# A change to a kernel

A Trainium2 kernel in raw Bass. Each change is traced through the code before it is run; then its result is given, and at the end why.

## The inputs

The reference program's inputs, by name, type and shape:

~~~text
x: float32 [4, 512, 512]
ctx_512: float32 [4, 512, 128]
L0_attn_Wq: float32 [512, 512]
L0_attn_Wk: float32 [512, 512]
L0_attn_Wv: float32 [512, 512]
L0_attn_Wo: float32 [512, 512]
L0_attn_gate: float32 [1, 16, 1, 1]
L0_xattn_Wq: float32 [128, 128]
L0_xattn_Wk: float32 [128, 128]
L0_xattn_gamma_raw: float32 []
L0_ffn_w_cls: float32 [64, 512]
L0_ffn_bias: float32 [64]
L0_ffn_w_gate_up: float32 [32, 512, 512]
L0_ffn_w_down: float32 [32, 256, 512]
L1_attn_w_q: float32 [512, 512]
L1_attn_w_k: float32 [512, 512]
L1_attn_w_v: float32 [512, 512]
L1_attn_w_o: float32 [512, 512]
L1_xattn_Wq: float32 [512, 512]
L1_xattn_Wkv_expand: float32 [1024, 128]
L1_xattn_Wout: float32 [512, 512]
L1_ffn_W1: float32 [2048, 512]
L1_ffn_W2: float32 [512, 2048]
L1_ffn_W3: float32 [2048, 512]
~~~

## The kernel

This version passes the check below. Parts that the changes do not touch are left out, as marked.

~~~python
from contextlib import ExitStack, contextmanager
from dataclasses import dataclass
import concourse.bass as bass
from concourse import mybir
ALU = mybir.AluOpType
ACT = mybir.ActivationFunctionType
AX = mybir.AxisListType
F32 = mybir.dt.float32
F32R = mybir.dt.float32r
BF16 = mybir.dt.bfloat16
I32 = mybir.dt.int32
U32 = mybir.dt.uint32
P = 128
B, S, D = 4, 512, 512
T = B * S
NT = S // P
NC = D // P
H, HD = 16, 32
HID = 2048
HC = P // HD
L = 128
EPS = 1e-5
# ... lines 23 to 48 left out
def constants(nc, env):
    with semaphores(nc) as take, ExitStack() as ctx:
# ... lines 51 to 55 left out
        def _(pool):
            pool.memset(ident[:], 0.0).then_inc(done, 1)
            pool.memset(env.minus_half[:], -0.5).then_inc(done, 1)
            pool.memset(env.blockmask[:], 1.0).then_inc(done, 1)
            pool.wait_ge(done, 3)
            mask = env.blockmask[:].rearrange("p (h w) -> p h w", w=HD + 1)
            pool.affine_select(out=mask, in_=mask, compare_op=ALU.is_ge, fill=0.0, base=0,
                               pattern=[[-HD, HC], [0, HD + 1]], channel_multiplier=1).then_inc(done, 1)
            pool.wait_ge(done, 4)
            pool.affine_select(out=mask, in_=mask, compare_op=ALU.is_ge, fill=0.0, base=HD - 1,
                               pattern=[[HD, HC], [0, HD + 1]], channel_multiplier=-1).then_inc(done, 1)
# ... lines 67 to 73 left out
def load_weights(nc, env, tag, jobs, also=None, sp_end=None, pool_aside=None, dve_aside=None):
    stages = [(n, r) for n, (w, _, _) in enumerate(jobs) for r in range(w.shape[0] // 512)]
    with semaphores(nc) as take, ExitStack() as ctx:
        sem = lambda n: take(f"{tag}_{n}")
# ... lines 78 to 84 stand in the diff
            banks += [(s, c) for c in range(jobs[n][0].shape[1] // P)]
        @block.sync
        def _(sp):
            for s, (n, r) in enumerate(stages):
                w = jobs[n][0]
                if s >= 2:
                    sp.wait_ge(turned, sum(1 for q, _ in banks if q <= s - 2))
                sp.dma_start(raw[:, s % 2, :, 0:w.shape[1]],
                             tiles(w[r * 512:(r + 1) * 512, :])).then_inc(loaded[s % 2], 16)
                if also is not None and s == 1:
                    also(sp)
            if sp_end is not None:
                sp_end(sp)
        if pool_aside is not None:
            @block.gpsimd
            def _(pool):
                pool_aside(pool)
        @block.tensor
        def _(pe):
            for u, (s, c) in enumerate(banks):
                pe.wait_ge(loaded[s % 2], 16 * (s // 2 + 1))
                if u >= 8:
                    pe.wait_ge(low_done, u - 7)
                for t in range(NT):
                    mm = pe.transpose(ps[:, u % 8, t * P:(t + 1) * P],
                                      raw[:, s % 2, t, c * P:(c + 1) * P], env.ident[:])
                mm.then_inc(turned, 1)
        @block.scalar
# ... lines 113 to 131 stand in the diff
                if dve_aside is not None:
                    dve_aside(dve, u)
class Signal:
    def __init__(self, nc, sem, per, start=None):
        self.sem, self.per, self.start = sem, per, per if start is None else start
        if self.start:
            nc.sync.sem_inc(sem, self.start)
    def wait(self, eng, b, n):
        assert self.start + n > 0
# ... lines 141 to 145 left out
def attention_layers(nc, env, tag, x_in, x_mid, x_out, wq, wk, wv, wo, routed, ctx_in, cross_wq, cross_wkv, cross_wo):
    LAYERS = 2
    ALL = LAYERS * B
    G = ALL * NC
    QUAD, PAIRS, STACKS, KROWS = HC, 2 * NT, 3, 3 * HD
    with semaphores(nc) as take, ExitStack() as ctx:
        def sb(name, shape, dtype=F32):
            return ctx.enter_context(nc.sbuf_tensor(f"{tag}_{name}", shape, dtype))
        def sem(name):
            return take(f"{tag}_{name}")
        def pair(name, shape):
            return sb(f"{name}_hi", shape, F32R), sb(f"{name}_lo", shape, F32R)
        wqT, wkT, wvT, woT = pair("wq", [P, NC, D]), pair("wk", [P, NC, D]), pair("wv", [P, NC, D]), sb("wo", [P, NC, D])
        cross_wvT, cross_wkT = [w[:, 0:1, :] for w in wvT], [w[:, 1:2, :] for w in wvT]
        XS = 2
        xs_all = sb("xs", [P, XS, NT, D])
        xs_in, ctx_loaded = [sem(f"xs_in{i}") for i in range(XS)], sem("ctx_loaded")
# ... lines 163 to 165 left out
        qk = sb("qk", [P, STACKS, 2, QUAD, S], F32R)
# ... lines 167 to 171 left out
        def xs(b):
            return xs_all[:, b % XS]
        def xs_loaded(eng, b):
            eng.wait_ge(xs_in[b % XS], 16 * (b // XS + 1))
        def load(sp, b):
            sp.dma_start(xs(b), mid_tiles[b - B] if cross(b) else x_tiles[b]).then_inc(xs_in[b % XS], 16)
# ... lines 178 to 190 left out
        stats, stat = sb("stats", [P, NT, 6]), sem("stat")
# ... lines 192 to 211 left out
        def add_rows(dve, b, j):
# ... lines 213 to 219 left out
            for k in range(GROUP):
# ... lines 221 to 223 left out
                dve.scalar_tensor_tensor(out=xs(b)[:, t, :], in0=landing(b, j, k), scalar=routed.weights[:, at:at + 1], in1=xs(b)[:, t, :],
                                         op0=ALU.mult, op1=ALU.add).then_inc(added, 1)
            if j % UNITS_T == UNITS_T - 1:
                dve.wait_ge(added, GROUP * (n + 1))
                dve.memset(add_carrier[:, n // UNITS_T:n // UNITS_T + 1], 0.0)
                dve.bn_stats(stats[:, t, :], xs(b)[:, t, :]).then_inc(stat, 1)
        def store_sum(sp, b, t):
            sp.wait_ge(added, GROUP * (UNITS_B * b + UNITS_T * (t + 1)))
            sp.dma_start(sum_rows[b, t], xs(b)[:, t, :]).then_inc(sum_out, 16)
# ... lines 233 to 250 left out
        ones = sb("ones", [P, HD])
        negmax, mrow = sb("negmax", [P, 2, NT * QUAD]), sb("mrow", [NT * QUAD, 2, P], F32R)
        mv, rstd, carrier = sb("mv", [P, NT, 2]), sb("rstd", [P, NT]), sb("carrier", [P, 1])
# ... lines 254 to 256 left out
        ps = ctx.enter_context(nc.psum_tensor(f"{tag}_ps", [P, 8, 512], F32))
# ... lines 258 to 261 left out
        STEPS = range(1 - NC, G + 2)
# ... lines 263 to 309 left out
        setup, rstd_done, xn_done = sem("setup"), sem("rstd_done"), sem("xn_done")
# ... lines 311 to 528 left out
        def _(act):
# ... lines 530 to 555 left out
            for g in STEPS:
                for s in range(PAIRS):
                    if has(g):
                        exponentials(g, s)
                    if s == 0 and has(g - 1):
# ... lines 561 to 563 left out
                        act.copy(weighed[:, 0, :], ps[:, NUM, :]).then_inc(values_out, 1)
                    if s == 1 and has(g - 1):
                        act.wait_ge(sums_done, NT * g)
                        act.copy(weighed[:, 1, :], ps[:, SUMS, :]).then_inc(sums_out, 1)
                    kind, b, u = unit(g, s)
                    if kind == "v":
                        act.wait_ge(v_ready, 2 * b + u + 1)
                        act.copy(v[:, b % 2, 2 * u:2 * u + 2, :], banks(("v", b, u))).then_inc(free(("v", b, u)), 1)
                    if kind == "x":
                        if cross(b):
                            act.wait_ge(cT_ready, b - B + 1)
                            act.copy(cT[0][:, 0, :], bank(("cT", b), 0)).then_inc(cT_hi, 1)
                        for i in range(2):
                            act.wait_ge(xT_ready, 2 * b + i + 1)
                            act.copy(xnT[0][:, 2 * i:2 * i + 2, :], banks(("xT", b, i))).then_inc(xT_hi, 1)
# ... lines 579 to 582 left out
                if has(g + 3):
                    if g + 3 >= 1:
                        act.wait_ge(stack_in[(g + 2) % STACKS], 16 * 3 * QUAD * ((g + 2) // STACKS + 1))
                    for i in range(2):
                        act.wait_ge(p_ready, 2 * (g + 3) + i + 1)
                        act.copy(part[:, 1 + i, :], bank(("p", g + 3), i)).then_inc(p_hi, 1)
        @block.vector
        def _(dve):
            def measure(b, t):
                if t == 0:
                    xs_loaded(dve, b)
                dve.bn_stats(stats[:, t, :], xs(b)[:, t, :]).then_inc(stat, 1)
            def statistics(b):
                dve.wait_ge(stat, 3 * NT * b + NT)
                dve.memset(carrier[:], 0.0)
                for t in range(NT):
                    dve.bn_aggr(mv[:, t, :], stats[:, t, :]).then_inc(stat, 1)
                dve.wait_ge(stat, 3 * NT * b + 2 * NT)
                for t in range(NT):
                    dve.tensor_scalar(mv[:, t, 1:2], mv[:, t, 1:2], EPS, None, ALU.add).then_inc(stat, 1)
            def layernorm(b):
                dve.wait_ge(rstd_done, b + 1)
                if not cross(b):
                    dve.wait_ge(sum_out, 16 * NT * (b + 1))
                for t in range(NT):
                    dve.tensor_scalar(xs(b)[:, t, :], xs(b)[:, t, :], mv[:, t, 0:1], rstd[:, t:t + 1],
                                      ALU.subtract, ALU.mult).then_inc(xn_done, 1)
            def maxima(g, s):
# ... lines 611 to 614 left out
                dve.reduce_max(negmax[:, g % 2, :].rearrange("p (j t) -> p j t", t=NT)[:, 2 * w:2 * w + 2, t], banks(("qk", g, s), 0, width(g, t)), AX.X, negate=True).then_inc(free(("qk", g, s)), 1)
            def maxima_rows(g):
# ... lines 617 to 622 left out
                dve.tensor_tensor(mrow[:, 1, :], raw, mrow[:, 0, :].bitcast(F32), ALU.subtract).then_inc(free(("mx", g)), 1)
            def low_weight(n):
                if n == 1:
# ... lines 626 to 628 left out
                    dve.tensor_tensor(wvT[1][:, 0, :], bank(("w", n), 1), wvT[0][:, 0, :].bitcast(F32), ALU.subtract).then_inc(free(("w", n)), 1)
                elif n < 3:
                    dve.wait_ge(w_hi, 1 if n == 0 else 4)
                    high, low = (w[:, :, n * P:(n + 2) * P].rearrange("p c (i e) -> p c i e", e=P) for w in wqT)
                    dve.tensor_tensor(low, banks(("w", n)).rearrange("p i (c e) -> p c i e", e=P), high.bitcast(F32), ALU.subtract
                                      ).then_inc(free(("w", n)), 1)
            def reciprocals(g, t):
                dve.wait_ge(sums_out, g + 1)
                dve.reciprocal(weighed[:, 1, t * P:(t + 1) * P], weighed[:, 1, t * P:(t + 1) * P]).then_inc(rec_done, 1)
            statistics(0)
            layernorm(0)
            dve.memset(ones[:], 1.0).then_inc(setup, 1)
            for g in STEPS:
# ... lines 642 to 644 left out
                for s in range(PAIRS):
# ... lines 646 to 656 left out
                    if kind == "o":
                        dve.wait_ge(y_ready, 2 * b + u + 1)
                        dve.wait_ge(res_in, 16 * (2 * b + u + 1))
                        dve.tensor_tensor(res[:], banks(("o", b, u)), res[:], ALU.add).then_inc(free(("o", b, u)), 1)
                    if kind == "x":
                        if cross(b):
                            dve.wait_ge(cT_hi, b - B + 1)
                            dve.tensor_tensor(cT[1][:, 0, :], bank(("cT", b), 0), cT[0][:, 0, :].bitcast(F32), ALU.subtract).then_inc(free(("cT", b)), 1)
                        for i in range(2):
                            dve.wait_ge(xT_hi, 2 * b + i + 1)
                            dve.tensor_tensor(xnT[1][:, 2 * i:2 * i + 2, :], banks(("xT", b, i)), xnT[0][:, 2 * i:2 * i + 2, :].bitcast(F32),
                                              ALU.subtract).then_inc(free(("xT", b, i)), 1)
# ... lines 669 to 672 left out
                if has(g + 3):
                    for i in range(2):
# ... lines 675 to 677 left out
                        low = dve.tensor_tensor(part[:, 3 * i, :], bank(("p", g + 3), i), part[:, 1 + i, :].bitcast(F32), ALU.subtract)
                    low.then_inc(free(("p", g + 3)), 1)
                if g < 0:
                    dve.memset(qk[KROWS:KROWS + 2, g % STACKS, 1].bitcast(F32), 1.0).then_inc(setup, 1)
# ... lines 682 to 685 left out
        def _(pool):
            def rstds(b):
                pool.wait_ge(stat, 3 * NT * (b + 1))
                pool.tensor_tensor(rstd[:], mv[:, :, 1], env.minus_half[:, 0:NT], ALU.pow).then_inc(rstd_done, 1)
# ... lines 690 to 698 left out
            for g in STEPS:
# ... lines 700 to 716 left out
                if g % NC == 0 and 1 <= g // NC + 1 < ALL:
                    rstds(g // NC + 1)
def attention_linear(nc, env, tag, x_in, x_out, wq, wk, wv, wo, gate):
    G = B * NC
    QUAD, PAIRS, STACKS, KROWS, LINS = HC, 2 * NT, 3, 3 * HD, 3
    CHUNKS = (0, 2, 1, 3)
    with semaphores(nc) as take, ExitStack() as ctx:
        def sb(name, shape, dtype=F32):
            return ctx.enter_context(nc.sbuf_tensor(f"{tag}_{name}", shape, dtype))
        def sem(name):
            return take(f"{tag}_{name}")
        def pair(name, shape):
            return sb(f"{name}_hi", shape, F32R), sb(f"{name}_lo", shape, F32R)
        wqT, wkT, wvT, woT = pair("wq", [P, NC, D]), pair("wk", [P, NC, D]), pair("wv", [P, NC, D]), sb("wo", [P, NC, D])
        v = sb("v", [P, 2, NT, D])
        xs_in = sem("xs_in")
        x_tiles = x_in.rearrange("(b t p) d -> b p t d", p=P, t=NT)
        x_rows, out_rows = (ap.rearrange("(b t p) d -> b t p d", p=P, t=NT) for ap in (x_in, x_out))
        def xs(b):
# ... lines 736 to 742 stand in the diff
        probs = sb("probs", [P, 2, QUAD, S])
        res = sb("res", [P, D])
# ... lines 745 to 747 left out
        turn1, turn2 = sb("turn1", [P, 2, S]), sb("turn2", [P, 2, S])
        lin = sb("lin", [P, LINS, S])
# ... lines 750 to 756 stand in the diff
        OUT_AT = {(0, PAIRS): 0, (1, 1): 1, (1, 3): 2, (1, 5): 3}
        VALUES_AT = {(2, 0): 0, (2, PAIRS): 1}
# ... lines 759 to 762 left out
        def out_unit(g, s):
            t, b = OUT_AT.get((g % NC, s)), g // NC - 1
            return (b, t) if t is not None and 0 <= b < B else None
        def values_unit(g, s):
            u, b = VALUES_AT.get((g % NC, s)), g // NC + 1
            return (b, u) if u is not None and 0 <= b < B else None
# ... lines 769 to 790 left out
        for g in STEPS:
            for s in range(PAIRS):
# ... lines 793 to 796 left out
                if linear_unit(g, s, 2) is not None:
                    place("m", linear_unit(g, s, 2))
                if linear_unit(g, s, 4) is not None:
# ... lines 800 to 804 left out
                if turn_unit(g, s) is not None:
# ... lines 806 to 819 left out
        def bank(key, i, lo=0, hi=512, rows=P):
            return ps[0:rows, 2 * (turn[key] % 3) + i, lo:hi]
# ... lines 822 to 828 stand in the diff
        kf_ready, kf_out, mem_ready, mem_done = sem("kf_ready"), sem("kf_out"), sem("mem_ready"), sem("mem_done")
        l_ready, l_out, l_rec, l_done = sem("l_ready"), sem("l_out"), sem("l_rec"), sem("l_done")
# ... lines 831 to 839 left out
        def _(sp):
            for dst, src in ((cosT, env.cos), (sinT, env.sin)):
                sp.dma_start(dst[:], src.rearrange("(c p) s -> p c s", p=P)).then_inc(const_in, 16)
            sp.dma_start(gate_e[:], gate.rearrange("a h b c -> (a b c h)").partition_broadcast(P)).then_inc(const_in, 16)
            def stack(g):
# ... lines 845 to 848 left out
                for r, pick in enumerate((slice(1, 3), slice(1, 4, 2), slice(0, 3, 2))):
                    for j in range(QUAD):
                        sp.dma_start(qk[r * HD:(r + 1) * HD, i, :, j, :].bitcast(F32),
                                     part[j * HD:(j + 1) * HD, pick, :].bitcast(F32)).then_inc(stack_in[i], 16)
# ... lines 853 to 880 left out
        def _(pe):
# ... lines 882 to 885 left out
            def scores_qk(g, s):
# ... lines 887 to 889 left out
                key = claim("qk", g, s)
                for i in range(2):
                    j = 2 * w + i
                    mm = pe.matmul(bank(key, i), qk[0:KROWS, g % STACKS, 0, j, t * P:(t + 1) * P], qk[0:KROWS, g % STACKS, 1, j, :],
                                   start=True, stop=True, skip_group_check=True)
                mm.then_inc(qk_ready, 1)
            def turn_maxima(g):
                wait_drained(pe, "qk", g, PAIRS - 1)
                key = claim("mx", g)
                pe.transpose(bank(key, 0, 0, P, NT * QUAD), negmax[:, g % 2, :], env.ident[:]).then_inc(mx_ready, 1)
            def scores_kq(g, s):
# ... lines 901 to 906 stand in the diff
                    mm = pe.matmul(bank(key, i), qk[0:KROWS + 2, g % STACKS, 1, j, t * P:(t + 1) * P], qk[0:KROWS + 2, g % STACKS, 0, j, :],
                                   start=True, stop=True, skip_group_check=True)
                mm.then_inc(kq_ready, 1)
            def weigh(g, t):
# ... lines 911 to 916 left out
                for j in range(QUAD):
                    mm = pe.matmul(ps[j * HD:(j + 1) * HD, NUM, :], v[:, g // NC % 2, t, at + j * HD:at + (j + 1) * HD], probs[:, t % 2, j, :],
                                   start=t == 0, stop=t == NT - 1, skip_group_check=True)
                mm.then_inc(values_done, 1)
            def add_up(g, t):
                if t == 0 and g >= 1:
                    pe.wait_ge(sums_out, g)
                for j in range(QUAD):
                    mm = pe.matmul(ps[j * HD:(j + 1) * HD, SUMS, :], ones[:], probs[:, t % 2, j, :],
# ... lines 926 to 954 left out
            def project(g):
# ... lines 956 to 958 left out
                for i, w in enumerate((wqT, wkT)):
# ... lines 960 to 962 left out
            def turn_x(b):
                for u in range(2):
                    key = claim("xT", b, u)
                    for i in range(2):
                        c = 2 * u + i
                        for t in range(NT):
                            if c == 0:
                                pe.wait_ge(xn_done, NT * b + t + 1)
                            mm = pe.transpose(bank(key, i, t * P, (t + 1) * P), xs(b)[:, t, c * P:(c + 1) * P], env.ident[:])
                    mm.then_inc(xT_ready, 1)
            def values(b, u):
                key = claim("v", b, u)
                for i in range(2):
                    t = 2 * u + i
                    for dc in range(NC):
                        mm = split_mm(pe, bank(key, i), [p[:, dc, t * P:(t + 1) * P] for p in xnT], [p[:, dc, :] for p in wvT], dc == 0, dc == NC - 1)
                mm.then_inc(v_ready, 1)
            def outputs(b, t):
                pe.wait_ge(o_done, NC * (b + 1))
                key = claim("o", b, t)
# ... lines 983 to 989 stand in the diff
                        memory(linear_unit(g, s, 3))
                    if has(g):
# ... lines 992 to 994 left out
                    if linear_unit(g, s, 2) is not None:
                        turn_features(linear_unit(g, s, 2))
                    if linear_unit(g, s, 4) is not None:
# ... lines 998 to 1006 left out
                    if turn_unit(g, s) is not None:
# ... lines 1008 to 1018 left out
        def _(act):
            def exponentials(g, s):
# ... lines 1021 to 1024 left out
                act.activation(probs[:, t % 2, 2 * w:2 * w + 2, :], banks(("kq", g, s)), ACT.Exp, scale=SCALE
                               ).then_inc(free(("kq", g, s)), 1)
            def high(m):
# ... lines 1028 to 1031 left out
                act.copy(part[:, 1:3, :], src[:]).then_inc(p_hi, 1)
            def feature_exp(m):
# ... lines 1034 to 1039 left out
                act.activation(raw[0][:], features(m)[:], ACT.Exp).then_inc(feat_exp, 1)
# ... lines 1041 to 1044 left out
            def values_copy(b, u):
                act.wait_ge(v_ready, 2 * b + u + 1)
                act.copy(v[:, b % 2, 2 * u:2 * u + 2, :], banks(("v", b, u))).then_inc(free(("v", b, u)), 1)
            def maxima_rows(g):
                wait_drained(act, "mx", g)
# ... lines 1050 to 1059 stand in the diff
                    if s == 0 and has(g - 1):
                        act.wait_ge(values_done, NT * g)
                        if g >= 2:
                            act.wait_ge(o_done, g - 1)
                        act.activation(weighed[:, 0, :], ps[:, NUM, :], ACT.Copy, scale=g_not[:, chunk(g - 1):chunk(g - 1) + 1]).then_inc(values_out, 1)
                    if s == 1 and has(g - 1):
                        act.wait_ge(sums_done, NT * g)
                        act.copy(weighed[:, 1, :], ps[:, SUMS, :]).then_inc(sums_out, 1)
# ... lines 1068 to 1079 left out
                    if linear_unit(g, s, 2) is not None:
                        m = linear_unit(g, s, 2)
                        act.wait_ge(kf_ready, m + 1)
                        act.copy(spare(m)[:, 0, :], bank(("m", m), 0)).then_inc(kf_out, 1)
                    if linear_unit(g, s, 4) is not None:
# ... lines 1085 to 1088 left out
                        act.activation(lin[:, m % LINS, :], bank(("l", m), 0), ACT.Copy, scale=g_sig[:, chunk(m):chunk(m) + 1]).then_inc(l_out, 1)
                        act.copy(spare(m)[:, 0, :], bank(("l", m), 1)).then_inc(free(("l", m)), 1)
                    if values_unit(g, s):
                        values_copy(*values_unit(g, s))
                    if turn_unit(g, s) is not None:
                        b = turn_unit(g, s)
                        for i in range(2):
                            act.wait_ge(xT_ready, 2 * b + i + 1)
                            act.copy(xnT[0][:, 2 * i:2 * i + 2, :], banks(("xT", b, i))).then_inc(xT_hi, 1)
# ... lines 1098 to 1101 left out
                if g % 2 and has(g + 3):
                    for i in range(2):
                        act.wait_ge(p_ready, g + 3 + i + 1)
                        act.copy(raw[i][:], banks(("p", g + 3 + i))).then_inc(free(("p", g + 3 + i)), 1)
                if values_unit(g, PAIRS):
# ... lines 1107 to 1127 stand in the diff
                if s == 0 and g >= 2:
                    dve.wait_ge(mx_ready, g - 1)
                dve.reduce_max(negmax[:, g % 2, :].rearrange("p (j t) -> p j t", t=NT)[:, 2 * w:2 * w + 2, t], banks(("qk", g, s)), AX.X, negate=True).then_inc(free(("qk", g, s)), 1)
            def maxima_rows(g):
# ... lines 1132 to 1137 left out
                dve.tensor_tensor(mrow[:, 1, :], first, mrow[:, 0, :].bitcast(F32), ALU.subtract).then_inc(free(("mx", g)), 1)
            def reciprocals(g, t):
                dve.wait_ge(sums_out, g + 1)
                dve.reciprocal(weighed[:, 1, t * P:(t + 1) * P], weighed[:, 1, t * P:(t + 1) * P]).then_inc(rec_done, 1)
            def rotate_first(m):
                dve.wait_ge(const_in, 16 * 3)
# ... lines 1144 to 1152 left out
            def feature(m):
                dve.wait_ge(feat_exp, m + 1)
                dve.wait_ge(feat_relu, m + 1)
                dve.scalar_tensor_tensor(out=features(m)[:], in0=raw[0][:], scalar=1.0, in1=features(m)[:],
                                         op0=ALU.min, op1=ALU.add).then_inc(feat_done, 1)
            def memory_out(m):
                mask = env.blockmask[:].rearrange("p (h w) -> p h w", w=HD + 1)[:, :, 0:HD]
                dve.wait_ge(mem_ready, m + 1)
                heads = lambda ap: ap.rearrange("p (h w) -> p h w", w=HD)
                dve.tensor_tensor(heads(spare(m)[:, 1, 0:P]), heads(bank(("m", m), 1, 0, P)), mask, ALU.mult).then_inc(mem_done, 1)
                dve.tensor_tensor(heads(spare(m)[:, 1, P:2 * P]), bank(("m", m), 1, P, P + HD).rearrange("p (o w) -> p o w", o=1).to_broadcast([P, HC, HD]), mask,
                                  ALU.mult).then_inc(free(("m", m)), 1)
            def add_residual(b, t):
                dve.wait_ge(y_ready, NT * b + t + 1)
                dve.wait_ge(res_in, 16 * (NT * b + t + 1))
                dve.tensor_tensor(res[:], bank(("o", b, t), 0), res[:], ALU.add).then_inc(free(("o", b, t)), 1)
# ... lines 1169 to 1191 stand in the diff
                    if has(g + 1):
                        maxima(g + 1, s)
                    if g % 2 == 0 and has(g + 2):
# ... lines 1195 to 1202 left out
                    for t in reciprocal_parts(g, s) if has(g - 1) else ():
                        reciprocals(g - 1, t)
                    if g % 2 and has(g + 1) and s >= 5:
# ... lines 1206 to 1212 stand in the diff
                        m = turn_unit(g, s)
                        for i in range(2):
                            dve.wait_ge(xT_hi, 2 * m + i + 1)
                            dve.tensor_tensor(xnT[1][:, 2 * i:2 * i + 2, :], banks(("xT", m, i)), xnT[0][:, 2 * i:2 * i + 2, :].bitcast(F32),
                                              ALU.subtract).then_inc(free(("xT", m, i)), 1)
# ... lines 1218 to 1221 left out
                for t in reciprocal_parts(g, PAIRS) if has(g - 1) else ():
                    reciprocals(g - 1, t)
                if g % 2 and has(g + 2):
# ... lines 1225 to 1238 stand in the diff
            def normalise(g):
                pool.wait_ge(rec_done, NT * (g + 1))
                pool.tensor_tensor(weighed[:, 0, :], weighed[:, 0, :], weighed[:, 1, :], ALU.mult).then_inc(norm_done, 1)
# ... lines 1242 to 1245 left out
                pool.tensor_tensor(oT[:, chunk(g), :], weighed[:, 0, :], lin[:, g % LINS, :], ALU.add).then_inc(o_done, 1)
            def linear(m):
# ... lines 1248 to 1254 stand in the diff
                    pool.wait_ge(mul1, g + 4)
                    pool.tensor_tensor(turn1[:], turn1[:], turn2[:], ALU.subtract).then_inc(rot1, 1)
                    pool.tensor_tensor(raw[1][:], raw[1][:], table(cosT, g + 2), ALU.mult).then_inc(mul3, 1)
                    low(g + 2)
                    pool.wait_ge(mul2, g // 2 + 2)
                    pool.wait_ge(mul3, g // 2 + 2)
                    pool.tensor_tensor(raw[1][:], raw[1][:], turn2[:], ALU.add).then_inc(rot2, 1)
                if g % 2 and has(g + 2):
                    low(g + 2)
                if has(g - 1):
                    normalise(g - 1)
                if g % 2 and has(g + 1):
# ... lines 1267 to 1273 stand in the diff
    env.ident, env.ident_r = sb("ident", [P, P]), sb("ident_r", [P, P], F32R)
    env.minus_half = sb("minus_half", [P, NT])
E_ROUTED, E_ALL, TOPK = 32, 64, 8
# ... lines 1277 to 1282 left out
def graph_and_router(nc, env, tag, x_in, x_out, ctx_in, wq, wk, gamma, w_cls, bias, slot_rows, none_row, slots, weights, w1, w3, w2, hadamard, w13T, w2T):
    with semaphores(nc) as take, ExitStack() as ctx:
        def sb(name, shape, dtype=F32):
            return ctx.enter_context(nc.sbuf_tensor(f"{tag}_{name}", shape, dtype))
        def sem(name):
            return take(f"{tag}_{name}")
# ... lines 1289 to 1302 left out
        wqT, wkT, wcT = sb("wqT", [P, L]), sb("wkT", [P, L]), sb("wcT", [P, NC, E_ALL])
# ... lines 1304 to 1313 left out
        xs, xo, xn = sb("xs", [P, NT, D]), sb("xo", [P, NT, D]), sb("xn", [P, 2, NT, D])
        stats, mv, rstd = (sb(n, [P, 2, NT, w]) for n, w in (("stats", 6), ("mv", 2), ("rstd", 1)))
        blend = sb("blend", [P, 3, NT])
        carrier, pool_carrier = sb("carrier", [P, 256]), sb("pool_carrier", [P, B])
# ... lines 1318 to 1321 left out
        before, ones = sb("before", [P, P], BF16), sb("ones", [P, P], BF16)
# ... lines 1323 to 1336 left out
        ps = ctx.enter_context(nc.psum_tensor(f"{tag}_ps", [P, 8, 512], F32))
# ... lines 1338 to 1343 left out
        in_sem, zeroed, xs_in, stored = sem("in"), sem("zeroed"), sem("xs_in"), sem("stored")
        ctx_loaded = [sem(f"ctx_loaded{i}") for i in range(2)]
        prep_pe, prep_act, prep_dve, prep_pool = sem("prep_pe"), sem("prep_act"), sem("prep_dve"), sem("prep_pool")
        turned, kept_qk = sem("turned"), sem("kept_qk")
# ... lines 1348 to 1351 left out
        stat, rstd_done, blending, blended = ([sem(f"{n}{k}") for k in range(2)] for n in ("stat", "rstd_done", "blending", "blended"))
        added, xn_done = sem("added"), sem("xn_done")
# ... lines 1354 to 1376 left out
        def _(sp):
            x_tiles, out_tiles, ctx_tiles = (ap.rearrange("(b t p) d -> b p t d", p=P, t=NT) for ap in (x_in, x_out, ctx_in))
            sp.dma_start(w_raw[:, 0, :], wq).then_inc(in_sem, 16)
            sp.dma_start(w_raw[:, 1, :], wk).then_inc(in_sem, 16)
# ... lines 1381 to 1385 left out
            sp.dma_start(xs[:], x_tiles[0]).then_inc(xs_in, 16)
# ... lines 1387 to 1414 left out
            for b in range(B):
                if b + 2 < B:
                    sp.wait_ge(turned, 3 * b + 1)
# ... lines 1418 to 1420 left out
                if b + 1 < B:
                    sp.wait_ge(blended[0], NT * (b + 1))
                    sp.dma_start(xs[:], x_tiles[b + 1]).then_inc(xs_in, 16)
# ... lines 1424 to 1432 left out
        def _(pe):
            def queries_keys(b):
# ... lines 1435 to 1441 left out
                mm.then_inc(turned, 1)
# ... lines 1443 to 1624 left out
        def _(dve):
# ... lines 1626 to 1660 left out
            def statistics(b, k, src):
                for t in range(NT):
                    dve.bn_stats(stats[:, k, t, :], src[:, t, :]).then_inc(stat[k], 1)
                at = (2 * NT + 1) * b
                dve.wait_ge(stat[k], at + NT)
                carry()
                for t in range(NT):
                    dve.bn_aggr(mv[:, k, t, :], stats[:, k, t, :]).then_inc(stat[k], 1)
                dve.wait_ge(stat[k], at + 2 * NT)
                dve.tensor_scalar(mv[:, k, :, 1:2], mv[:, k, :, 1:2], EPS, None, ALU.add).then_inc(stat[k], 1)
# ... lines 1671 to 1809 left out
        def _(pool):
# ... lines 1811 to 1837 left out
            def rstds(b, k):
                pool.wait_ge(stat[k], (2 * NT + 1) * (b + 1))
                pool.tensor_tensor(rstd[:, k, :, 0], mv[:, k, :, 1], env.minus_half[:, 0:NT], ALU.pow).then_inc(rstd_done[k], 1)
# ... lines 1841 to 1885 left out
def experts(nc, env, tag, slot_rows, out_rows, w_gate_up, w_down, w2T, w2_mixed):
    F = 2 * I_DIM // P
    G = I_DIM // P
    CT = CAP // P
    PAIRS = E_ROUTED // 2
    with semaphores(nc) as take, ExitStack() as ctx:
        def sb(name, shape, dtype=F32):
            return ctx.enter_context(nc.sbuf_tensor(f"{tag}_{name}", shape, dtype))
# ... lines 1894 to 1908 left out
        ps = ctx.enter_context(nc.psum_tensor(f"{tag}_ps", [P, 8, 512], F32))
# ... lines 1910 to 1912 left out
        turned, x_hi_done, x_lo_done = signals("turned", 1), signals("x_hi_done", 1), signals("x_lo_done", 1)
# ... lines 1914 to 1928 left out
        def _(sp):
            def load(i, u):
                e = i * 2 + u
                turned[u].wait(sp, i, 0)
                sp.dma_start(rows[:, u], rows_dram[bass.ds(e, 1)].rearrange("e p t d -> (e p) t d")).then_inc(rows_in[u].sem, 16)
                gu_lo_done[u].wait(sp, i, 0)
                d_lo_done[u].wait(sp, i, 0)
                sp.dma_start(raw_gu[:, u], gu_dram[bass.ds(e, 1)].rearrange("e p c f -> (e p) c f")).then_inc(w_in[u].sem, 16)
                sp.dma_start(raw_d[:, u], d_dram[bass.ds(e, 1)].rearrange("e p c f -> (e p) c f")).then_inc(w_in[u].sem, 16)
# ... lines 1938 to 2050 left out
        def _(dve):
            def low(dst, src, hi, sig):
# ... lines 2053 to 2098 left out
def network(nc, env, tag, x_in, x_out, w13T, w2_mixed):
    CHUNKS = HID // P
    TOTAL = B * CHUNKS
    AHEAD, LOADS, LATER = 2, 4, 3
    NORM_AT, TURN_AT = 6, (9, 10)
    with semaphores(nc) as take, ExitStack() as ctx:
        def sb(name, shape, dtype=F32):
            return ctx.enter_context(nc.sbuf_tensor(f"{tag}_{name}", shape, dtype))
        def sem(name):
            return take(f"{tag}_{name}")
# ... lines 2109 to 2112 left out
        xs, res = sb("xs", [P, NT, D]), sb("res", [P, NT, D])
# ... lines 2114 to 2116 left out
        stats, mv, rstd, carrier = sb("stats", [P, NT, 6]), sb("mv", [P, NT, 2]), sb("rstd", [P, NT]), sb("carrier", [P, 1])
        ps = ctx.enter_context(nc.psum_tensor(f"{tag}_ps", [P, 8, 512], F32))
# ... lines 2119 to 2139 left out
        slab_in, xs_in, res_in, out_sem = [sem(f"slab_in{i}") for i in range(LOADS)], sem("xs_in"), sem("res_in"), sem("out")
        split_hi, split_lo = sem("split_hi"), sem("split_lo")
        stat, rstd_done, xn_done, xT_ready, xT_hi = sem("stat"), sem("rstd_done"), sem("xn_done"), sem("xT_ready"), sem("xT_hi")
# ... lines 2143 to 2266 left out
        def _(dve):
# ... lines 2268 to 2277 left out
            def statistics(b):
                dve.wait_ge(xs_in, 16 * (b + 1))
                for t in range(NT):
                    dve.bn_stats(stats[:, t, :], xs[:, t, :]).then_inc(stat, 1)
                at = (2 * NT + 1) * b
                dve.wait_ge(stat, at + NT)
                dve.memset(carrier[:], 0.0)
                for t in range(NT):
                    dve.bn_aggr(mv[:, t, :], stats[:, t, :]).then_inc(stat, 1)
                dve.wait_ge(stat, at + 2 * NT)
                dve.tensor_scalar(mv[:, :, 1:2], mv[:, :, 1:2], EPS, None, ALU.add).then_inc(stat, 1)
            def layernorm(b):
                dve.wait_ge(rstd_done, b + 1)
                for t in range(NT):
                    dve.tensor_scalar(xs[:, t, :], xs[:, t, :], mv[:, t, 0:1], rstd[:, t:t + 1], ALU.subtract, ALU.mult).then_inc(xn_done, 1)
# ... lines 2293 to 2325 left out
def decoder(nc, arg, out):
    env = Env()
    env.cos, env.sin = arg["cos"], arg["sin"]
# ... lines 2329 to 2336 left out
    with ExitStack() as ctx:
        alloc_consts(nc, env, ctx)
        with nc.sbuf_tensor("blockmask", [P, HC * (HD + 1)], F32) as env.blockmask:
# ... lines 2340 to 2380 left out
~~~

## The check

Each version is built for the chip and then run in the instruction-level simulator with its race detector on. The run must end, and the outputs must be finite and agree with the reference within bounds. A version can fail by a data race, a semaphore race, a deadlock, NaN or inf, wrong values, a read of memory that it has not written, or a refusal by the build. The simulator fills memory that was never written with NaN and refuses most reads of bytes that still belong to an earlier tile.

## Change 1, to the kernel above

~~~diff
--- before.py
+++ after.py
@@ -78,7 +78,8 @@
         raw = ctx.enter_context(nc.sbuf_tensor(f"{tag}_raw", [P, 2, NT, 512], F32))
         ps = ctx.enter_context(nc.psum_tensor(f"{tag}_ps", [P, 8, 512], F32))
         loaded = [sem(f"loaded{i}") for i in range(2)]
-        turned, high_done, low_done = sem("turned"), sem("high_done"), sem("low_done")
+        turned, high_done, low_done, plain_done = sem("turned"), sem("high_done"), sem("low_done"), sem("plain_done")
+        assert all(low is not None for _, _, low in jobs[:-1]) and jobs[-1][1].shape[1] <= 8
         block = ctx.enter_context(nc.Block())
         banks = []
         for s, (n, _) in enumerate(stages):
@@ -113,19 +114,14 @@
         def _(act):
             for u, (s, c) in enumerate(banks):
                 n, r = stages[s]
-                if jobs[n][2] is None:
-                    continue
                 act.wait_ge(turned, u + 1)
-                act.copy(jobs[n][1][:, c, r * 512:(r + 1) * 512], ps[:, u % 8, :]).then_inc(high_done, 1)
+                act.copy(jobs[n][1][:, c, r * 512:(r + 1) * 512], ps[:, u % 8, :]).then_inc(plain_done if jobs[n][2] is None else high_done, 1)
         @block.vector
         def _(dve):
             for u, (s, c) in enumerate(banks):
                 n, r = stages[s]
                 cols = slice(r * 512, (r + 1) * 512)
-                if jobs[n][2] is None:
-                    dve.wait_ge(turned, u + 1)
-                    dve.tensor_copy(jobs[n][1][:, c, cols], ps[:, u % 8, :]).then_inc(low_done, 1)
-                else:
+                if jobs[n][2] is not None:
                     dve.wait_ge(high_done, sum(1 for q, _ in banks[:u + 1] if jobs[stages[q][0]][2] is not None))
                     dve.tensor_tensor(jobs[n][2][:, c, cols], ps[:, u % 8, :],
                                       jobs[n][1][:, c, cols].bitcast(F32), ALU.subtract).then_inc(low_done, 1)
@@ -736,7 +732,33 @@
             return v[:, b % 2]
         def load(sp, b):
             sp.dma_start(xs(b), x_tiles[b]).then_inc(xs_in, 16)
-        load_weights(nc, env, f"{tag}_w", [(wq, *wqT), (wk, *wkT), (wv, *wvT), (wo, woT, None)], also=lambda sp: load(sp, 0))
+        stats, mv, rstd, carrier = sb("stats", [P, NT, 6]), sb("mv", [P, NT, 2]), sb("rstd", [P, NT]), sb("carrier", [P, 1])
+        stat, rstd_done, xn_done = sem("stat"), sem("rstd_done"), sem("xn_done")
+        def statistics(dve, b):
+            dve.wait_ge(xs_in, 16 * (b + 1))
+            for t in range(NT):
+                dve.bn_stats(stats[:, t, :], xs(b)[:, t, :]).then_inc(stat, 1)
+            dve.wait_ge(stat, 3 * NT * b + NT)
+            dve.memset(carrier[:], 0.0)
+            for t in range(NT):
+                dve.bn_aggr(mv[:, t, :], stats[:, t, :]).then_inc(stat, 1)
+            dve.wait_ge(stat, 3 * NT * b + 2 * NT)
+            for t in range(NT):
+                dve.tensor_scalar(mv[:, t, 1:2], mv[:, t, 1:2], EPS, None, ALU.add).then_inc(stat, 1)
+        def layernorm(dve, b, t):
+            dve.wait_ge(rstd_done, b + 1)
+            dve.tensor_scalar(xs(b)[:, t, :], xs(b)[:, t, :], mv[:, t, 0:1], rstd[:, t:t + 1],
+                              ALU.subtract, ALU.mult).then_inc(xn_done, 1)
+        def rstds(pool, b):
+            pool.wait_ge(stat, 3 * NT * (b + 1))
+            pool.tensor_tensor(rstd[:], mv[:, :, 1], env.minus_half[:, 0:NT], ALU.pow).then_inc(rstd_done, 1)
+        def first_norm(dve, u):
+            if u == 2 * NC - 1:
+                statistics(dve, 0)
+            if u >= 3 * NC and u - 3 * NC < NT:
+                layernorm(dve, 0, u - 3 * NC)
+        load_weights(nc, env, f"{tag}_w", [(wq, *wqT), (wk, *wkT), (wv, *wvT), (wo, woT, None)], also=lambda sp: load(sp, 0),
+                     pool_aside=lambda pool: rstds(pool, 0), dve_aside=first_norm)
         xnT, oT = pair("xnT", [P, NC, S]), sb("oT", [P, NC, S])
         part = sb("part", [P, 4, S], F32R)
         qk = sb("qk", [P, STACKS, 2, QUAD, S], F32R)
@@ -750,7 +772,6 @@
         gate_e, g_sig, g_not = sb("gate_e", [P, H]), sb("g_sig", [P, NC]), sb("g_not", [P, NC])
         ones = sb("ones", [P, HD])
         negmax, mrow = sb("negmax", [P, 2, NT * QUAD]), sb("mrow", [NT * QUAD, 2, P], F32R)
-        stats, mv, rstd, carrier = sb("stats", [P, NT, 6]), sb("mv", [P, NT, 2]), sb("rstd", [P, NT]), sb("carrier", [P, 1])
         ps = ctx.enter_context(nc.psum_tensor(f"{tag}_ps", [P, 8, 512], F32))
         NUM, SUMS = 6, 7
         STEPS = range(1 - NC, G + 2)
@@ -822,7 +843,7 @@
         drained = [sem(f"drained{i}") for i in range(3)]
         stack_in, mx_in = [sem(f"stack_in{i}") for i in range(STACKS)], sem("mx_in")
         res_in, res_out, const_in = sem("res_in"), sem("res_out"), sem("const_in")
-        setup, gates, stat, rstd_done, xn_done = sem("setup"), sem("gates"), sem("stat"), sem("rstd_done"), sem("xn_done")
+        ones_set, rows_set, gates = sem("ones_set"), sem("rows_set"), sem("gates")
         xT_ready, xT_hi, p_ready, v_ready = sem("xT_ready"), sem("xT_hi"), sem("p_ready"), sem("v_ready")
         mul1, rot1, mul2, mul3, rot2 = sem("mul1"), sem("rot1"), sem("mul2"), sem("mul3"), sem("rot2")
         p_hi, p_lo, feat_exp, feat_relu, feat_done = sem("p_hi"), sem("p_lo"), sem("feat_exp"), sem("feat_relu"), sem("feat_done")
@@ -901,6 +922,8 @@
                 t, w = s // 2, s % 2
                 if s == 0:
                     pe.wait_ge(mx_in, 32 * (g + 1))
+                    if g == 0:
+                        pe.wait_ge(rows_set, 1)
                 key = claim("kq", g, s)
                 for i in range(2):
                     j = 2 * w + i
@@ -983,7 +1006,7 @@
                 for dc in range(NC):
                     mm = pe.matmul(bank(key, 0), oT[:, dc, t * P:(t + 1) * P], woT[:, dc, :], start=dc == 0, stop=dc == NC - 1, skip_group_check=True)
                 mm.then_inc(y_ready, 1)
-            pe.wait_ge(setup, 2)
+            pe.wait_ge(ones_set, 1)
             for g in STEPS:
                 for s in range(PAIRS):
                     if linear_unit(g, s, 3) is not None:
@@ -1050,10 +1073,12 @@
                 for r in range(2):
                     act.dma_start(qk[KROWS + r:KROWS + r + 1, g % STACKS, 0].rearrange("o j (t k) -> o (j t) k", k=P).bitcast(F32),
                                   mrow[:, r, :].bitcast(F32)).then_inc(mx_in, 16)
-            act.wait_ge(const_in, 16 * 3)
-            act.activation(gate_e[:], gate_e[:], ACT.Exp, scale=-1.0).then_inc(gates, 1)
-            act.wait_ge(gates, 2 + 2 * HC)
             for g in STEPS:
+                if g == STEPS[0] + 1:
+                    act.wait_ge(const_in, 16 * 3)
+                    act.activation(gate_e[:], gate_e[:], ACT.Exp, scale=-1.0).then_inc(gates, 1)
+                if g == -1:
+                    act.wait_ge(gates, 2 + 2 * HC)
                 for s in range(PAIRS):
                     if has(g):
                         exponentials(g, s)
@@ -1107,21 +1132,6 @@
                     values_copy(*values_unit(g, PAIRS))
         @block.vector
         def _(dve):
-            def statistics(b):
-                dve.wait_ge(xs_in, 16 * (b + 1))
-                for t in range(NT):
-                    dve.bn_stats(stats[:, t, :], xs(b)[:, t, :]).then_inc(stat, 1)
-                dve.wait_ge(stat, 3 * NT * b + NT)
-                dve.memset(carrier[:], 0.0)
-                for t in range(NT):
-                    dve.bn_aggr(mv[:, t, :], stats[:, t, :]).then_inc(stat, 1)
-                dve.wait_ge(stat, 3 * NT * b + 2 * NT)
-                for t in range(NT):
-                    dve.tensor_scalar(mv[:, t, 1:2], mv[:, t, 1:2], EPS, None, ALU.add).then_inc(stat, 1)
-            def layernorm(b, t):
-                dve.wait_ge(rstd_done, b + 1)
-                dve.tensor_scalar(xs(b)[:, t, :], xs(b)[:, t, :], mv[:, t, 0:1], rstd[:, t:t + 1],
-                                  ALU.subtract, ALU.mult).then_inc(xn_done, 1)
             def maxima(g, s):
                 t, w = s // 2, s % 2
                 dve.wait_ge(qk_ready, PAIRS * g + s + 1)
@@ -1169,23 +1179,22 @@
             def linear_reciprocals(m, t):
                 wait_drained(dve, "l", m)
                 dve.reciprocal(spare(m)[:, 0, t * P:(t + 1) * P], spare(m)[:, 0, t * P:(t + 1) * P]).then_inc(l_rec, 1)
-            dve.memset(ones[:], 1.0).then_inc(setup, 1)
-            dve.memset(qk[KROWS:KROWS + 2, :, 1].bitcast(F32), 1.0).then_inc(setup, 1)
-            dve.wait_ge(gates, 1)
-            dve.tensor_scalar(gate_e[:], gate_e[:], 1.0, None, ALU.add).then_inc(gates, 1)
-            dve.wait_ge(gates, 2)
-            for j in range(HC):
-                quarter = slice(j * HD, (j + 1) * HD)
-                dve.reciprocal(g_sig[quarter, :], gate_e[quarter, :].rearrange("p (c j) -> p j c", j=HC)[:, j, :]).then_inc(gates, 1)
-            dve.wait_ge(gates, 2 + HC)
-            for j in range(HC):
-                quarter = slice(j * HD, (j + 1) * HD)
-                dve.tensor_scalar(g_not[quarter, :], g_sig[quarter, :], -1.0, 1.0, ALU.mult, ALU.add).then_inc(gates, 1)
-            statistics(0)
-            for t in range(NT):
-                layernorm(0, t)
+            def gate_shares():
+                dve.wait_ge(gates, 1)
+                dve.tensor_scalar(gate_e[:], gate_e[:], 1.0, None, ALU.add).then_inc(gates, 1)
+                dve.wait_ge(gates, 2)
+                for j in range(HC):
+                    quarter = slice(j * HD, (j + 1) * HD)
+                    dve.reciprocal(g_sig[quarter, :], gate_e[quarter, :].rearrange("p (c j) -> p j c", j=HC)[:, j, :]).then_inc(gates, 1)
+                dve.wait_ge(gates, 2 + HC)
+                for j in range(HC):
+                    quarter = slice(j * HD, (j + 1) * HD)
+                    dve.tensor_scalar(g_not[quarter, :], g_sig[quarter, :], -1.0, 1.0, ALU.mult, ALU.add).then_inc(gates, 1)
+            dve.memset(ones[:], 1.0).then_inc(ones_set, 1)
             for g in STEPS:
                 b, c = g // NC, g % NC
+                if g == STEPS[0] + 1:
+                    gate_shares()
                 for s in range(PAIRS):
                     if linear_unit(g, s, 3) is not None:
                         memory_out(linear_unit(g, s, 3))
@@ -1206,7 +1215,7 @@
                         for t in (s - 5,) if s < 7 else (2, 3):
                             linear_reciprocals(g + 1, t)
                     if c == 1 and 1 <= b + 1 < B and s < NT:
-                        layernorm(b + 1, s)
+                        layernorm(dve, b + 1, s)
                     if out_unit(g, s):
                         add_residual(*out_unit(g, s))
                     if turn_unit(g, s) is not None:
@@ -1225,14 +1234,11 @@
                     for t in range(NT):
                         linear_reciprocals(g + 2, t)
                 if c == 0 and 1 <= b + 1 < B:
-                    statistics(b + 1)
+                    statistics(dve, b + 1)
                 if out_unit(g, PAIRS):
                     add_residual(*out_unit(g, PAIRS))
         @block.gpsimd
         def _(pool):
-            def rstds(b):
-                pool.wait_ge(stat, 3 * NT * (b + 1))
-                pool.tensor_tensor(rstd[:], mv[:, :, 1], env.minus_half[:, 0:NT], ALU.pow).then_inc(rstd_done, 1)
             def low(m):
                 pool.wait_ge(p_hi, m + 1)
                 pool.tensor_tensor(part[:, 0:4:3, :], features(m)[:], part[:, 1:3, :].bitcast(F32), ALU.subtract).then_inc(p_lo, 1)
@@ -1248,7 +1254,8 @@
                 pool.wait_ge(l_out, m + 1)
                 pool.wait_ge(l_rec, NT * (m + 1))
                 pool.tensor_tensor(lin[:, m % LINS, :], lin[:, m % LINS, :], spare(m)[:, 0, :], ALU.mult).then_inc(l_done, 1)
-            rstds(0)
+            pool.memset(qk[KROWS:KROWS + 2, :, 1].bitcast(F32), 1.0).then_inc(rows_set, 1)
+            pool.wait_ge(rows_set, 1)
             for g in STEPS:
                 b, c = g // NC, g % NC
                 if g % 2 == 0 and has(g + 2):
@@ -1267,7 +1274,7 @@
                     linear(g + 1)
                     linear(g + 2)
                 if c == 0 and 1 <= b + 1 < B:
-                    rstds(b + 1)
+                    rstds(pool, b + 1)
 def alloc_consts(nc, env, ctx):
     def sb(name, shape, dtype=F32):
         return ctx.enter_context(nc.sbuf_tensor(name, shape, dtype))
~~~

### Trace

1. Inventory, in diff order.
- `load_weights`: new semaphore `plain_done`, a new assert on `jobs`. ACT now copies the plain job (no low half) into `jobs[n][1]`; DVE skips that job.
- `attention_linear` head: `stats, mv, rstd, carrier` and `stat, rstd_done, xn_done` are made before `load_weights`. `statistics`, `layernorm`, `rstds` take the engine. `first_norm` and `rstds(pool, 0)` run inside the loading block.
- The later allocation is removed; `setup` splits into `ones_set` and `rows_set`.
- `scores_kq`: PE waits on `rows_set` at g == 0, s == 0. The PE head waits on `ones_set` only.
- ACT: the gate exponential moves to g = -2, the wait on `gates` to g = -1.
- DVE: the old helpers go; `gate_shares` runs at g = -2; the first norm leaves the block.
- Pool: it sets rows 96 and 97 of `qk`; `rstds(0)` leaves.

2. Loading, counts. The four jobs give one 512-row stage each and NC = 4 chunks, so u = 0..15, with `wo` at u = 12..15. PE does `pe.wait_ge(low_done, u - 7)` from u = 8: 1 at u = 8, 5 at u = 12, 8 at u = 15. Does losing the four `wo` increments starve it? DVE still increments `low_done` for u = 0..11, total 12, so the greatest need is met. Count k is still unit k-1, because plain units come last; the assert holds that with `all(low is not None for _, _, low in jobs[:-1])` and `woT` has shape[1] = 4.

3. Loading, banks. Could PE overwrite a bank that ACT is reading for `wo`? Units 12..15 sit in banks 4..7 and no u = 16 follows. Unit 12 reuses bank 4 of unit 4 after `low_done` reaches 5; unit 4's DVE subtraction waited for `high_done`, so ACT's read of it is over too. ACT reads bank 4 only after `act.wait_ge(turned, 13)`, and `then_inc(turned, 1)` sits on the last transpose; the Trainium skill's TensorE page has matmuls complete in program order. The new operand is a ScalarE read of fp32 PSUM into SBUF, which is legal. At bank 4, DVE no longer reads for u = 12.

4. `high_done`. DVE waits for the count of split units in `banks[:u + 1]`: 1 at u = 0, 12 at u = 11. ACT's plain copies go to `plain_done`, so they cannot fill that count early. Nothing printed waits on `plain_done`; it only carries the completion.

5. Other callers of `load_weights`. The calls in other functions are in left-out lines; whether their jobs meet the assert cannot be read here, and nothing printed contradicts it.

6. First norm in the loading block. SP issues stage 0, stage 1, then `load(sp, 0)`, with no wait between them. At u = 7, DVE, having finished its subtraction, waits `xs_in` 16. Four `bn_stats` bring `stat` to 4; the wait is 3*4*0+4 = 4. Four `bn_aggr` bring 8; the wait is 8. Four additions bring 12. Pool waits `stat` 12 and reads `mv[:, :, 1]` and `env.minus_half`, which `constants` wrote with a Pool memset. It writes `rstd` and raises `rstd_done` to 1.
At u = 12..15, `layernorm(dve, 0, 0..3)` waits `rstd_done` 1, which also covers the additions into `mv`.

7. Can this block the load? DVE stands still at u = 7 until x arrives; SP needs `turned` 4 for stage 2 and 8 for stage 3. PE produces units 0..7 without DVE, and the x load is issued before stage 2's wait. At u = 8, PE needs `low_done` 1, already given. DVE's wait at u = 12 depends on Pool only, whose `rstds(pool, 0)` needs only DVE's `stat`. No cycle.

8. Names and lifetimes. `xs(b)` returns `v[:, b % 2]`, and `v` is allocated above. `stats` and the others now exist before the call; `sem("stat")` appears once, since the later tuple lost its three names. The temporary `raw` of 16 KiB stands beside few large buffers at that point, so the small statistics tiles do not press on space.

9. Carry-over into the main block. After the first block `stat` = 12, `rstd_done` = 1, `xn_done` = 4, as the old head would leave them. PE `turn_x(0)` waits `xn_done` 1..4, met. `statistics(dve, 1)` waits `xs_in` 32 and `stat` 16, then 20, ending at 24; `rstds(pool, 1)` waits 24; `layernorm(dve, 1, s)` waits `rstd_done` 2. Last b = 3: `stat` 48, `rstd_done` 4. All agree.

10. `ones` and rows. `ones` is written by DVE and `ones_set` is 1 before PE starts. Rows 96 and 97, index 1, of all three stacks are written by Pool. Is anything reading them earlier? `scores_qk` reads `qk[0:KROWS, ...]`, rows 0..95; the stack DMAs write rows `r*HD:(r+1)*HD`, 0..95; ACT's DMA writes rows 96 and 97 at index 0. The first reader is `scores_kq(0, 0)`, which waits `rows_set` 1, and every later one follows it on PE. Since one memset covers all stacks, g = 1 and g = 2 need no further wait. Pool on SBUF at start partition 96 is legal.

11. Gate chain. ACT at g = -2 waits `const_in` 48 and raises `gates` to 1. DVE waits 1, then raises 2; four reciprocals bring 6 = 2 + HC; four more bring 10 = 2 + 2*HC, what ACT waits for at g = -1. Each read on DVE of `gate_e` or `g_sig` follows a wait that covers its writer.

12. Could the move deadlock? DVE holds at the head of g = -2 until ACT leaves g = -3. ACT's printed work in g = -3 is the turn copies of x, needing PE, and at its tail `p_ready` 1 and 2. The projections need `xnT` lows, written by DVE beside the same `turn_unit`; the exact (g, s) is left out, but projecting at the tail of g = -3 requires the turn in that step on all engines. `values_unit(-3, ...)` gives g % NC = 1, no key, so nothing there. In g = -2, ACT's exponential comes first, so later waits on DVE's rotations start after it. At g = -1 the ten increments depend on DVE's head of g = -2 alone.

13. Are the shares read before g = -1? `g_not` is used under `has(g - 1)`, so g >= 1. `g_sig` is used at `linear_unit(g, s, 4)`, whose table is left out; DVE takes its reciprocals as `linear_reciprocals(g + 1, t)` at odd g and s >= 5, so unit 0 comes at g = -1, after the wait.

14. Weighing. No count, bank or byte range fails. The riskiest new access is PE's read of Pool-written rows 96 and 97, closed by `pe.wait_ge(rows_set, 1)`; next is `g_sig` on ACT, closed by `act.wait_ge(gates, 2 + 2 * HC)`. The remaining doubt lies in left-out callers and tables. The forecast is that the version passes.

Verdict before the run: it passes the check (chance of passing: 87 in 100).

### Result

The version passed the check. It also gave the right result on a Trainium2 chip.

## Why change 1 passed

A near version failed with a data race:

~~~text
RaceCondition: Serialization hazard (Pool instruction with Q7 core 0 writing SBUF partitions 96-111 then Pool instruction with Q7 core 6 writing SBUF partitions 96-111): the earlier instruction is Pool instruction #14 and engine Pool is only synchronized with Pool instructions through #13 when the current instruction issues; two Q7 cores both reading, or both writing, the same 16 SBUF partitions at the same time can corrupt data and hang the Pool engine (seen on trn2 hardware). Make the Pool engine wait for the earlier instruction's completion before it issues the current one.
Earlier instruction:
[cut]
~~~

From that version to this one:

~~~diff
--- before.py
+++ after.py
@@ -1256,4 +1256,5 @@
                 pool.tensor_tensor(lin[:, m % LINS, :], lin[:, m % LINS, :], spare(m)[:, 0, :], ALU.mult).then_inc(l_done, 1)
             pool.memset(qk[KROWS:KROWS + 2, :, 1].bitcast(F32), 1.0).then_inc(rows_set, 1)
+            pool.wait_ge(rows_set, 1)
             for g in STEPS:
                 b, c = g // NC, g % NC
~~~

The weakest place is Pool's own order around `pool.memset(qk[KROWS:KROWS + 2, :, 1].bitcast(F32), 1.0)`. That fill stood on DVE before and starts at partition KROWS = 96. Q7 cores are counted from the operand's start, so core 0 writes in the 16 partitions from 96. A Pool instruction that starts at partition 0 serves the same partitions with core 6.

The line that keeps them apart is `pool.wait_ge(rows_set, 1)`: Pool issues nothing further until the memset has completed. The near version lacks exactly that line. Its message names core 0, then core 6, both writing partitions 96-111, with Pool synchronized only through #13 when #14 is the earlier one. Instruction #14 is this memset: it starts at partition 96, where core 0 serves 96-111, and the one added line, which waits for it alone, removes the fault. The later one is likely the first full-height `pool.tensor_tensor` of g = -2; the message is cut and that block is partly left out. PE's `pe.wait_ge(rows_set, 1)` orders PE, not Pool against itself.

The Trainium skill's GPSIMD page says consecutive Pool instructions are no barrier between cores, and asks for a semaphore wait where one core reads what another wrote. The write-against-write rule, worded by partitions and not by bytes, comes from the message. The passing version ran correctly on a chip; no chip run of the near one is shown.

The trace in hindsight. The forecast was right, but the trace never met the risk that the near version shows. Step 10 checked the memset's readers and ended at "Pool on SBUF at start partition 96 is legal", which is true but leaves out which cores serve those partitions. Step 1 lists the memset without the added `pool.wait_ge(rows_set, 1)`, and no step asks about the next Pool instruction.

Step 14 is false in "The riskiest new access is PE's read of Pool-written rows": the near run fails on Pool's write followed by Pool's write. Step 12 is inexact in "the ten increments depend on DVE's head of g = -2 alone": nine are DVE's, and the first is ACT's own, from its exponential at g = -2; its conclusion stands.

The counts hold when redone: `low_done` 12 against a need of 8, `stat` 12 to 48, `gates` 10. Steps 5, 12 and 13 rest partly on left-out lines; the pass settles them for the simulator.

To carry over. When an instruction starting at a nonzero partition is moved to Pool, work out which Q7 cores serve its partitions, counted from its start, and check that Pool waits for its completion before a Pool instruction with another start touches the same 16 partitions in the same way (both reading, or both writing).
